# A change to a kernel

A Trainium2 kernel in raw Bass. Each change is traced through the code before it is run; then its result is given, and at the end why.

## The inputs

From the reference program:

~~~python
kernel_name = 'mk_adaln_d1_jaxref_r8_2682d9'
_drawn_inputs = setup_inputs
def setup_inputs(seed: int=0):
    np.random.seed(seed)
    _w = jnp.asarray
    def _L0_attn_setup():
        import jax, jax.numpy as jnp
        import numpy as np
        DIM_IN, DIM_K, DIM_V, NH = (128, 128, 128, 16)
        DK, DV = (DIM_K // NH, DIM_V // NH)
        key = jax.random.key(seed)
        kx, kq, kk, kv = jax.random.split(key, 4)
        x = jax.random.normal(kx, (4, 256, DIM_IN), dtype=jnp.float32)
        Wq = jax.random.normal(kq, (DIM_K, DIM_IN), dtype=jnp.float32) / np.sqrt(DIM_IN)
        Wk = jax.random.normal(kk, (DK, DIM_IN), dtype=jnp.float32) / np.sqrt(DIM_IN)
        Wv = jax.random.normal(kv, (DV, DIM_IN), dtype=jnp.float32) / np.sqrt(DIM_IN)
        return {'x': x, 'Wq': Wq, 'Wk': Wk, 'Wv': Wv}
    _L0_attn_in = _L0_attn_setup()
    def _L0_ffn_setup():
        import jax, jax.numpy as jnp
        import numpy as np
        TOP_K = 2
        key = jax.random.key(seed)
        ks = jax.random.split(key, 6)
        B, T, H, E, F = (2, 256, 128, 8, 512)
        s = 0.02
        return {'hidden_states': jax.random.normal(ks[0], (B, T, H), dtype=jnp.float32), 'router_w': jax.random.normal(ks[1], (E, H), dtype=jnp.float32) * s, 'w1': jax.random.normal(ks[2], (E, F, H), dtype=jnp.float32) * s, 'b1': jax.random.normal(ks[3], (E, F), dtype=jnp.float32) * s, 'w2': jax.random.normal(ks[4], (E, H, F), dtype=jnp.float32) * s, 'b2': jax.random.normal(ks[5], (E, H), dtype=jnp.float32) * s}
    _L0_ffn_in = _L0_ffn_setup()
    _L0_c = _w((lambda *s: np.random.randn(*s).astype(np.float32) * 0.05)(8, 128))
    _L0_wmod = _w((lambda *s: np.random.randn(*s).astype(np.float32) * 0.05)(128, 6 * 128) * 128 ** (-0.5))
    _d = {'L0_attn_x': _L0_attn_in['x'], 'L0_attn_Wq': _L0_attn_in['Wq'], 'L0_attn_Wk': _L0_attn_in['Wk'], 'L0_attn_Wv': _L0_attn_in['Wv'], 'L0_ffn_router_w': _L0_ffn_in['router_w'], 'L0_ffn_w1': _L0_ffn_in['w1'], 'L0_ffn_b1': _L0_ffn_in['b1'], 'L0_ffn_w2': _L0_ffn_in['w2'], 'L0_ffn_b2': _L0_ffn_in['b2'], 'L0_c': _L0_c, 'L0_wmod': _L0_wmod}
    _x0 = _d['L0_attn_x']
    _d['L0_attn_x'] = jax.random.normal(jax.random.fold_in(jax.random.key(seed), 1), (8, 512, 128), dtype=_x0.dtype)
    del _x0
    return _d
def setup_inputs(seed=0):
    import zlib
    import numpy as np
    out = dict(_drawn_inputs(seed))
    spreads = {}
    factors = {'L0_ffn_router_w': 6.366,
     'L0_ffn_w1': 6.052,
     'L0_ffn_b1': 8.0,
     'L0_ffn_w2': 5.951,
     'L0_ffn_b2': 8.0}
    for name, (base, spread) in spreads.items():
        noise = np.random.default_rng([zlib.crc32(name.encode()), seed]).standard_normal(out[name].shape)
        drawn = base * np.exp(spread * noise) if base else spread * noise
        out[name] = jnp.asarray(drawn.astype(out[name].dtype))
    for name, factor in factors.items():
        out[name] = (out[name] * factor).astype(out[name].dtype)
    return out
~~~

## The kernel

This version passes the check below. Parts that the changes do not touch are left out, as marked.

~~~python
import math
import concourse.bass as bass
from concourse import mybir
from contextlib import ExitStack
FP32 = mybir.dt.float32
BF16 = mybir.dt.bfloat16
I32 = mybir.dt.int32
ALU = mybir.AluOpType
ACT = mybir.ActivationFunctionType
AX = mybir.AxisListType
B, S, D = 8, 512, 128
NH, DK = 16, 8
T = S // 128
# ... lines 14 to 16 left out
TS = 128
CHUNK = (6, 2)
NTILES = (2 * B * S + E * (TS - 1)) // TS
FULL = -(-(2 * CHUNK[0] * S - E * (TS - 1)) // TS)
TOUCHED = (2 * CHUNK[0] * S + E * (TS - 1)) // TS
TILES = [FULL, NTILES - FULL]
CAP = B * S + TS
LISTS = 2 * E
ROW = D + 16
G = 4
NG = NH // G
SCALE = DK ** -0.5
EPS = 1e-5
QUAD = 32
CONSTS = 4 * 128 + E + NT + 1
KEYS = slice(2 * DK, 3 * DK)
START = 64
SEMAPHORES = """
    xn_done xT_done hT_done proj_done hi_done rest_done mid_done lo_done v_set v_copied ring_full ring_used ring_copied
    score_done exp_done pv_done att_out xn2_done rows_own top_own slot_own meta_own begun to_set share_done
# ... lines 37 to 46 left out
class Chain:
    def __init__(self, eng, sem, at=0, passed=None):
        self.eng, self.sem, self.at, self.passed = eng, sem, at, passed
    def link(self, ins):
        ins.then_inc(self.sem, 1)
        self.at = self.at + 1
        self.eng.wait_ge(self.sem, START + self.at)
# ... lines 54 to 60 left out
def adaln_block(nc, x, wq_t, wkv_t, router_t, w1_t, b1_t, w2_t, b2, c_t, wmod, constants, shift_rows, fill_rows, out):
    q_parts = nc.dram_tensor("q_parts", (B, 3, DK, NH, S), BF16, kind="Internal").ap()
    k_parts = nc.dram_tensor("k_parts", (B, 128, 3, 128), BF16, kind="Internal").ap()
    v_cols = nc.dram_tensor("v_cols", (B, 128, T * QUAD), FP32, kind="Internal").ap()
    h_sorted = nc.dram_tensor("h_sorted", (E * CAP + E * TS, ROW), FP32, kind="Internal").ap()
    y_rows = nc.dram_tensor("y_rows", (2 * B * S + 2 * E * TS, D), FP32, kind="Internal").ap()
    out_rows = out.rearrange("b s d -> (b s) d")
    ctx = ExitStack()
    with ctx:
# ... lines 70 to 75 left out
        ident, before, ones = (consts[:, 128 * n:128 * (n + 1)] for n in range(3))
# ... lines 77 to 79 left out
        wkv = sb("wkv", [D, QUAD])
        rw = sb("rw", [D, QUAD])
# ... lines 82 to 93 left out
        ps = ctx.enter_context(nc.psum_tensor("ps", [128, 8 * 512], FP32))
        def bank(n, count=1):
            return ps[:, 512 * n:512 * (n + count)]
        Q = [sb(f"Q{p}", [128, NH, S], BF16) for p in (0, 1)]
        K = [sb(f"K{p}", [128, 2, S], BF16) for p in (0, 1)]
        V = [sb(f"V{p}", [128, T, QUAD]) for p in (0, 1)]
# ... lines 100 to 112 left out
        def load_operands(eng, b, p, loaded, begin=0, end=3):
            for blk in range(begin, end):
                rows = slice(QUAD * blk, QUAD * blk + 3 * DK)
                eng.dma_start(Q[p][rows, :, :].rearrange("p h t -> p (h t)"),
                              q_parts[b, blk].rearrange("d h t -> d (h t)")[:, None, :].to_broadcast([DK, 3, NH * S])
                              ).then_inc(loaded[p], 16)
                for n in (0, 1):
                    eng.dma_start(K[p][rows, n, :].rearrange("p (q t) -> p q t", q=T),
                                  k_parts[b].rearrange("(q c) i t -> c i q t", q=T)[KEYS].rearrange("c i q t -> (c i) q t")
                                  ).then_inc(loaded[p], 16)
            if begin == 0:
                eng.dma_start(V[p][:].rearrange("p t c -> p (t c)"), v_cols[b]).then_inc(loaded[p], 16)
# ... lines 125 to 138 left out
        with nc.Block() as block:
# ... lines 140 to 150 left out
            def _(eng):
                rows = x.rearrange("b (t p) d -> p (b t) d", p=128)
                for c in range(XC // 2):
                    these = slice(c * NT // XC, (c + 1) * NT // XC)
# ... lines 155 to 166 left out
        P = [sb(f"P{p}", [128, G, S]) for p in (0, 1)]
        EARLIER, MIDDLE, LATER = slice(0, NT // XC), slice(NT // XC, NT // 2), slice(NT // 2, NT)
        def carved(tensor, order, at, *shape):
            flat = tensor[:].rearrange(order)
            flat = flat if flat.dtype == FP32 else flat.bitcast(FP32)
            part = flat[:, at:at + math.prod(shape)]
# ... lines 173 to 178 left out
        SETS, SET = 6, 3 * (S + 128)
        all_parts = sb("parts", [D, SETS * SET], BF16)
        q_part = [all_parts[:, SET * n:SET * n + 3 * S].rearrange("d (i s) -> d i s", i=3) for n in range(SETS)]
        kv_part = [all_parts[:, SET * n + 3 * S:SET * (n + 1)].rearrange("d (i s) -> d i s", i=3) for n in range(SETS)]
        vcol = [sb(f"vcol{n}", [128, T, QUAD]) for n in range(SETS)]
        stored = [sem(f"stored{n}") for n in range(SETS)]
        STORES = 3 * 16
        xn = [carved(P[0], in_P, 512 * p, T, D) for p in (0, 1)]
        hT = [carved(P[0], in_P, 1024 + 512 * p, S) for p in (0, 1)]
        rest = [carved(P[1], in_P, 1024 * p, 2, S) for p in (0, 1)]
# ... lines 189 to 191 left out
        kv = [carved(P[1], in_P, 1024 * p + 640, 128) for p in (0, 1)]
        QUERIES, KEYS_VALUES = 0, 1
        IN_TURN = (KEYS_VALUES, QUERIES)
        WIDE = (S, 128)
# ... lines 196 to 203 left out
        def projected(b, n):
            return bank(front(b) + 1 + n)[:, 0:WIDE[n]]
# ... lines 206 to 226 left out
        def prepare_sync(eng):
            rows = x.rearrange("b (t p) d -> p (b t) d", p=128)
            for c in range(XC // 2, XC):
                these = slice(c * NT // XC, (c + 1) * NT // XC)
# ... lines 231 to 233 left out
            for p in (0, 1):
                for blk in range(3):
                    eng.dma_start(K[p][QUAD * blk + 24:QUAD * blk + 32, 1, :], shift_rows).then_inc(rows_loaded, 16)
# ... lines 237 to 246 left out
        def prepare_gpsimd(eng):
            for operand in (rw, K[0], K[1]):
# ... lines 249 to 272 left out
        def quarters_of(operand, quarters):
            words = operand[:].bitcast(FP32).rearrange("p h t -> p (h t)")
            return [words[:, n * NH * S // 8:(n + 1) * NH * S // 8] for n in quarters]
        def prepare_scalar(eng):
            def clear(p, quarters):
                for part in quarters_of(Q[p], quarters):
# ... lines 279 to 281 left out
            def modulate(b):
                eng.wait_ge(xT_done, START + b + 1)
                eng.wait_ge(proj_done, START + b - 1)
                nc.scalar.activation(hT[b % 2], bank(front(b)), ACT.Identity, bias=mod_T[:, 0, b:b + 1],
                                     scale=mod_T[:, 1, b:b + 1]).then_inc(hT_done, 1)
            def hi(b):
                eng.wait_ge(proj_done, START + b + 1)
                eng.wait_ge(vt_done, START + b - 1)
                nc.scalar.copy(kv[b % 2], projected(b, KEYS_VALUES)).then_inc(kv_out, 1)
                eng.wait_ge(stored[b % SETS], START + b // SETS * STORES)
                for n in IN_TURN:
                    nc.scalar.copy(part(b, n, 0), projected(b, n)).then_inc(hi_done, 1)
            def mid(b):
                for order, n in enumerate(IN_TURN):
                    eng.wait_ge(rest_done, START + b * 2 + order + 1)
                    nc.scalar.copy(part(b, n, 1), rest_of(b, n)).then_inc(mid_done, 1)
# ... lines 298 to 306 left out
            nc.scalar.copy(mod_T[:], bank(7)[:, 0:6 * B].rearrange("p (k b) -> p k b", k=6)).then_inc(mod_out, 1)
# ... lines 308 to 324 left out
        def prepare_vector(eng):
            def take(b):
# ... lines 327 to 343 left out
                eng.tensor_copy(vcol[k][:, :, 0:DK],
                                bank(front(b) + 3)[:, 0:T * QUAD].rearrange("p (t c) -> p t c", t=T)[:, :, 0:DK]).then_inc(v_copied, 1)
# ... lines 346 to 376 left out
        def prepare_tensor(eng):
            def turn_rows(b):
# ... lines 379 to 382 left out
                for t in range(T):
                    ins = eng.transpose(bank(front(b))[:, 128 * t:128 * (t + 1)], xn[b % 2][:, t, :], ident)
                ins.then_inc(xT_done, 1)
            def project(b):
# ... lines 387 to 389 left out
                for q in range(T):
                    ins = eng.matmul(projected(b, KEYS_VALUES)[QUAD * q:QUAD * (q + 1), :], wkv[:], hT[b % 2][:, 128 * q:128 * (q + 1)],
                                     start=True, stop=True, tile_position=(0, QUAD * q))
                ins.then_inc(proj_done, 1)
            def turn_values(b):
                eng.wait_ge(kv_out, START + b + 1)
                eng.wait_ge(v_copied, START + b - 1)
                eng.transpose(bank(front(b) + 3)[:, 0:128], kv[b % 2], ident).then_inc(vt_done, 1)
            eng.wait_ge(c_loaded, START + 32)
            eng.wait_ge(silu_done, START + 1)
            for k in range(6):
                ins = eng.matmul(bank(7)[:, k * B:(k + 1) * B], wm[:, D * k:D * (k + 1)], siluT[:], start=True, stop=True)
            ins.then_inc(col_done, 1)
# ... lines 403 to 418 left out
        neg_max = [sb(f"neg_max{p}", [128, G * T]) for p in (0, 1)]
        neg_max_T = [sb(f"neg_max_T{p}", [G * T, 128]) for p in (0, 1)]
        max_rest = [sb(f"max_rest{p}", [G * T, 128]) for p in (0, 1)]
        max_parts = [sb(f"max_parts{p}", [G * T, 3, 128], BF16) for p in (0, 1)]
        att_u = [sb(f"att_u{p}", [128, S]) for p in (0, 1)]
        recip = [sb(f"recip{p}", [128, T, NH]) for p in (0, 1)]
        sums_T = [sb(f"sums_T{p}", [NH, S]) for p in (0, 1)]
        gated = sb("gated", [128, T, D])
        xn2 = [carved(diag, in_diag, 512 * p, T, D) for p in (0, 1)]
        hT2 = carved(diag, in_diag, 1024, S)
        hs = [carved(diag, in_diag, 1536 + T * ROW * p, T, ROW) for p in (0, 1)]
        heads_T = [carved(diag, in_diag, 1536 + 2 * T * ROW + S * p, S) for p in (0, 1)]
# ... lines 431 to 436 left out
        above = carved(diag, in_diag, 1536 + 2 * T * ROW + 2 * S, T * E * E).rearrange("p (t e f) -> p t e f", t=T, e=E)
# ... lines 438 to 459 left out
        XD, YD, HD, UD = 8, 16, 5, 3
# ... lines 461 to 464 left out
        w1_now = [carved(all_parts, in_parts, HELD * p, F + FC + D) for p in range(HD - 1)] + [carved(P[1], in_P, fifth, F + FC + D)]
        hid = [carved(all_parts, in_parts, HELD * p + 644, FC, TS) for p in range(HD - 1)] + [carved(P[1], in_P, fifth + 644, FC, TS)]
        xsT = [carved(all_parts, in_parts, HELD * p + 1156, TS) for p in range(HD - 1)] + [carved(P[1], in_P, fifth + 1156, TS)]
        ys = [carved(P[0], in_P, D * p, D) for p in range(YD)]
        masked = carved(P[1], in_P, 0, NT, E)
        CD = 4
        y = [carved(Q[p // 2], in_Q, 2048 * (p % 2), T, 2, D) for p in range(CD)]
        first = [carved(Q[p // 2], in_Q, 2048 * (p % 2) + 1024, T, D) for p in range(CD)]
        res = [carved(Q[p // 2], in_Q, 2048 * (p % 2) + 1536, T, D) for p in range(CD)]
        RING = 3
        REGROUPS = (G + 1) * 16
        GROUPS = B * NG
# ... lines 477 to 489 left out
        def top_ops(end):
            return sum(8 + (1 if b in ON_DVE else 3) for b in range(end))
        ring_full, ring_used, ring_copied, score_done, exp_done, pv_done, att_out = (
            sem(n) for n in ("ring_full", "ring_used", "ring_copied", "score_done", "exp_done", "pv_done", "att_out"))
        max_split, x1_own, var2_done, rstd2_own, xn2_done, rows_own, top_own, slot_own, meta_own, begun = (
            sem(n) for n in ("max_split", "x1_own", "var2_done", "rstd2_own", "xn2_done", "rows_own", "top_own", "slot_own",
                             "meta_own", "begun"))
        shift_loaded = [sem(f"shift_loaded{p}") for p in (0, 1)]
        regrouped = [sem(f"regrouped{p}") for p in (0, 1)]
        routed = [sem(f"routed{p}") for p in (0, 1)]
        spare_filled, filled = sem("spare_filled"), sem("filled")
        tile_loaded = [sem(f"tile_loaded{p}") for p in range(XD)]
        scattered = [sem(f"scattered{p}") for p in range(YD)]
        to_set, w_copied, xsT_done, xsT_out, up_done, gelu_done, down_done, y_out, share_done, weight_own = (
            sem(n) for n in ("to_set", "w_copied", "xsT_done", "xsT_out", "up_done", "gelu_done", "down_done", "y_out", "share_done",
                             "weight_own"))
        first_done, mix_own, sum_done = sem("first_done"), sem("mix_own"), sem("sum_done")
        recip_done, lower_set, gap_own = sem("recip_done"), sem("lower_set"), sem("gap_own")
        y_loaded = [sem(f"y_loaded{p}") for p in range(CD)]
        out_stored = [sem(f"out_stored{p}") for p in range(CD)]
# ... lines 510 to 516 stand in the diff
            return slice(g % NG * G, g % NG * G + G)
        def tokens_of(b):
            return slice(b * T, (b + 1) * T)
        def batch_at(g, n):
            b = (g - n) // NG - 1
            return b if (g - n) % NG == 0 and 0 <= b < B else None
        TURN_LATE, LOGITS_LATE = (GROUPS - 1, 1, 1), (GROUPS - 1, 2, 3)
        def ring_order():
            units = [("maximum", 0, n // G, n % G) for n in range(G * T)] + [("maxima turned", 0)]
            units += [("maximum", 1, n // G, n % G) for n in range(G * T)]
            for g in range(GROUPS):
                for s in range(T):
                    for j in range(G):
                        if g + 2 < GROUPS:
                            units.append(("maximum", g + 2, s, j))
                        if s == 0 and j == 1 and g + 1 < GROUPS:
                            units.append(("maxima turned", g + 1))
                        if s == 1 and j == 3 and batch_at(g, 1) is not None:
                            units.append(("heads turned", batch_at(g, 1)))
                        if s == 3 and j == 3 and batch_at(g, 3) in IN_LOOP:
# ... lines 537 to 556 left out
        DOWN_BANK = [6, 7]
        def ring_bank(*unit):
            return bank(LATE_BANK) if unit in LATE_UNITS else bank(4 + RING_AT[unit] % RING)
# ... lines 560 to 573 left out
        def add_attention(eng, b, parts=(0, 1, 2)):
# ... lines 575 to 585 left out
        def variance(eng, b, parts=(0, 1)):
# ... lines 587 to 611 left out
        def rows(eng, b, parts=(0, 1)):
# ... lines 613 to 684 left out
        def full_tiles(eng):
# ... lines 686 to 703 left out
            assert own.at == META_RUNS
        def first_list(eng):
# ... lines 706 to 712 left out
            assert own.at == META_FIRST
        def lists_begun(eng):
# ... lines 715 to 723 left out
            assert own.at == META_SPLIT
        def other_tiles(eng, part):
            own = Chain(eng, meta_own, META_SPLIT + sum(META_PARTS[:part]))
            most, n, these = B * T, TILES[1], slice(TILES[0], NTILES)
# ... lines 728 to 757 left out
            assert own.at == META_SPLIT + sum(META_PARTS[:part + 1])
# ... lines 759 to 763 left out
        def late_loads(eng, b):
# ... lines 765 to 767 left out
            for t in range(T):
                at = b * 2 * S + t * 2 * 128
                eng.dma_start(y[b % CD][:, t, :, :], y_rows[at:at + 2 * 128, :].rearrange("(p n) d -> p n d", n=2)
                              ).then_inc(late_loaded[(b - CHUNK[0]) * T + t], 16)
        def late_store(eng, k):
            b, t, p = late_place(2 * k)
            eng.wait_ge(tail_sum, START + CHUNK[0] - MIXED + k + 1)
            at = b * S + t * 128
            eng.dma_start(out_rows[at:at + 256, :].rearrange("(t p) d -> p t d", p=128), res[p][:, t:t + 2, :]).then_inc(out_stored[p], 16)
        AHEAD, TURNS, UPS = 4, 4, 2
        MIXED = 3
        ROUTE_SEVENTH_AT = {2: 0, 5: 1, 14: 2, 17: 3}
        ROUTE_LAST_AT = {26: 0, 27: 1, 29: 2, 31: 3}
        FILL_AT = {FULL - 3: range(0, 3), FULL - 2: range(3, 6), FULL - 1: range(6, E)}
        COMBINE_AT = {TOUCHED + 6 + 3 * b: b for b in range(MIXED)}
        LOAD_Y_AT = {TOUCHED + 9: (0,), TOUCHED + 10: (1,), TOUCHED + 12: (2,), TOUCHED + 14: (3,)}
        with nc.Block() as block:
            @block.sync
            def _(eng):
                def shift(g):
                    eng.wait_ge(max_split, START + (g + 1) * 4)
                    for blk in range(3):
                        at = QUAD * blk + 24
# ... lines 791 to 797 stand in the diff
                        at = (m * G + j) * DK
                        eng.dma_start(heads_T[b % 2][at:at + DK, :], att_u[g % 2][QUAD * j:QUAD * j + DK, :]).then_inc(regrouped[g % 2], 16)
                    eng.dma_start(sums_T[b % 2][m * G:(m + 1) * G, :], att_u[g % 2][DK:128:QUAD, :]).then_inc(regrouped[g % 2], 16)
                def fill(experts):
                    eng.wait_ge(meta_own, START + META_SPLIT + 1)
                    for e in experts:
                        at = eng.value_load(fill_at[0:1, e:e + 1], min_val=0, max_val=E * CAP - TS)
                        eng.dma_start(h_sorted[bass.ds(at, TS), :], fill_rows[TS * e:TS * (e + 1), :]).then_inc(filled, 16)
                def load_tile(t):
                    if t == 0:
                        eng.wait_ge(meta_own, START + META_FIRST)
                        for p in (0, 1):
                            eng.wait_ge(routed[p], CHUNK[0] // 2 * (2 * T * 16))
                    if t == TILES[0]:
                        eng.wait_ge(meta_own, START + META_ALL)
                        eng.wait_ge(filled, START + E * 16)
                        eng.wait_ge(spare_filled, START + 16)
                        for p in (0, 1):
                            eng.wait_ge(routed[p], B // 2 * (2 * T * 16))
                    if t >= XD:
                        eng.wait_ge(to_set, START + t - XD + 1)
                    at = eng.value_load(tile_row[0:1, t:t + 1], min_val=0, max_val=E * CAP + (E - 1) * TS)
                    eng.dma_start(xs[t % XD][:], h_sorted[bass.ds(at, TS), :]).then_inc(tile_loaded[t % XD], 16)
                def load_y(b):
# ... lines 822 to 824 left out
                    if b >= CD:
                        eng.wait_ge(mix_own, START + mix_ops(b - CD + 1))
                    eng.dma_start(y[b % CD], y_rows[b * 2 * S:(b + 1) * 2 * S, :].rearrange("(t p n) d -> p t n d", p=128, n=2)
                                  ).then_inc(y_loaded[b % CD], 16)
                def store(b):
                    if b < MIXED:
                        eng.wait_ge(sum_done, START + (b + 1) * T)
                    else:
                        eng.wait_ge(tail_sum, START + b - MIXED + 1)
                    eng.dma_start(out_rows[b * S:(b + 1) * S, :].rearrange("(t p) d -> p t d", p=128), res[b % CD]).then_inc(out_stored[b % CD], 16)
                prepare_sync(eng)
                shift(0)
                for k in range(SETS):
                    eng.wait_ge(stored[k], START + tiles_at(k, SETS, B) * STORES)
                eng.wait_ge(cleared, START + 8)
                load_operands(eng, 1, 1, batch_loaded, 0, 3)
                eng.wait_ge(row_out, START + B)
                eng.dma_start(h_sorted[E * CAP:, :], fill_rows[E * TS:, :]).then_inc(spare_filled, 16)
                for g in range(GROUPS):
# ... lines 844 to 850 stand in the diff
                    if g + 1 < GROUPS:
                        shift(g + 1)
                    if g == GROUPS - 2:
                        regroup(g - 1)
                    if refill:
                        load_operands(eng, b, b % 2, batch_loaded, 1, 3)
                regroup(GROUPS - 2)
                for t in range(NTILES):
                    load_tile(t)
                    if t == XD - 2:
                        regroup(GROUPS - 1)
                    if t in FILL_AT:
                        fill(FILL_AT[t])
                    for b in LOAD_Y_AT.get(t, ()):
                        load_y(b)
                load_y(4)
                store(0)
                load_y(5)
                for b in range(1, MIXED + 1):
# ... lines 870 to 878 left out
            def _(eng):
                def maximum(g, s, j):
                    if g % NG == 0 and s == 0 and j == 0:
                        eng.wait_ge(batch_loaded[buffer_of(g)], START + (g // NG // 2 + 1) * (16 * LOADS))
                    unit = ("maximum", g, s, j)
                    wait_free(eng, *unit)
                    for q in range(128 // QUAD):
                        at = 128 * s + QUAD * q
                        ins = eng.matmul(ring_bank(*unit)[QUAD * q:QUAD * (q + 1), :], Q[buffer_of(g)][:, g % NG * G + j, at:at + QUAD],
                                         K[buffer_of(g)][:, 0, :], start=True, stop=True, tile_position=(0, QUAD * q))
                    ins.then_inc(ring_full, 1)
                def sums_turned(eng, b, to):
                    for t in range(T):
                        ins = eng.transpose(to[:, NH * t:NH * (t + 1)], sums_T[b % 2][:, 128 * t:128 * (t + 1)], ident[0:NH, 0:NH])
                    return ins
                def turn_maxima(g):
                    wait_taken(eng, "maximum", g, T - 1, G - 1)
                    b = batch_at(g - 1, 1)
                    if b is not None:
                        for p in (0, 1):
                            eng.wait_ge(regrouped[p], START + (b + 1) * (NG // 2) * REGROUPS)
                    wait_free(eng, "maxima turned", g)
                    if b is not None:
# ... lines 902 to 925 stand in the diff
                        eng.wait_ge(regrouped[p], START + (b + 1) * (NG // 2) * REGROUPS)
                    wait_free(eng, "sums turned", b)
                    sums_turned(eng, b, ring_bank("sums turned", b)).then_inc(ring_full, 1)
                def turn_heads(b):
                    wait_free(eng, "heads turned", b)
                    for t in range(T):
                        ins = eng.transpose(ring_bank("heads turned", b)[:, 128 * t:128 * (t + 1)],
                                            heads_T[b % 2][:, 128 * t:128 * (t + 1)], ident)
                    ins.then_inc(ring_full, 1)
                def modulation_row(b):
                    if b == 0:
                        eng.wait_ge(rest_done, START + B * 2)
                        eng.wait_ge(v_copied, START + B)
                    if b >= 4:
                        eng.wait_ge(row_out, START + b - 3)
                    eng.wait_ge(diag_done, START + b // 2 + 1)
                    eng.matmul(bank(b % 4), ones, diag[:, b, :, :].rearrange("p k d -> p (k d)"), start=True, stop=True).then_inc(row_done, 1)
                def turn_batch(b):
                    eng.wait_ge(rows_own, START + (b + 1) * ROWS_OPS)
                    wait_free(eng, "rows turned", b)
                    for t in range(T):
                        ins = eng.transpose(ring_bank("rows turned", b)[:, 128 * t:128 * (t + 1)], hs[b % 2][:, t, 0:D], ident)
                    ins.then_inc(ring_full, 1)
                def logits(b):
                    wait_taken(eng, "rows turned", b)
                    wait_free(eng, "logits", b)
                    for t in range(T):
                        ins = eng.matmul(ring_bank("logits", b)[:, E * t:E * (t + 1)], hT2[:, 128 * t:128 * (t + 1)], rw[:, 0:E],
                                         start=True, stop=True)
                    ins.then_inc(ring_full, 1)
# ... lines 956 to 961 left out
                def turn_rows(t):
# ... lines 963 to 965 left out
                    eng.transpose(bank(TURN_BANK[t % 2])[:, 0:TS], xs[t % XD][:, 0:D], ident).then_inc(xsT_done, 1)
                def up(t):
# ... lines 968 to 971 left out
                    for c in range(FC):
                        ins = eng.matmul(bank(t % UD)[:, TS * c:TS * (c + 1)], w1_now[t % HD][:, 128 * c:128 * (c + 1)], xsT[t % HD],
                                         start=True, stop=True)
                    ins.then_inc(up_done, 1)
                def down(t):
# ... lines 977 to 980 left out
                    for c in range(FC):
                        ins = eng.matmul(bank(DOWN_BANK[t % 2])[:, 0:D], hid[t % HD][:, c, :], W2[:, bass.ds(e, 1), c, :].rearrange("p a d -> p (a d)"),
                                         start=(c == 0), stop=(c == FC - 1))
                    ins.then_inc(down_done, 1)
# ... lines 985 to 987 left out
                for g in (0, 1):
                    for n in range(G * T):
                        b = g * (G * T) + n - 5
                        if b >= 0 and b % 3 == 0 and b // 3 < B:
                            modulation_row(b // 3)
                        maximum(g, n // G, n % G)
                    if g == 0:
                        turn_maxima(0)
                eng.wait_ge(row_out, START + B)
                eng.wait_ge(rows_loaded, START + 7 * 16)
                for g in range(GROUPS):
                    for s in range(T):
                        for j in range(G):
                            if g + 2 < GROUPS:
                                maximum(g + 2, s, j)
                            if j % 2 == 0:
                                scores(g, s, j // 2)
                            if s == 1 and j == 3 and batch_at(g, 1) is not None:
                                turn_heads(batch_at(g, 1))
                            if s == 3 and j == 3 and batch_at(g, 3) in IN_LOOP:
                                turn_batch(batch_at(g, 3))
                            if (g, s, j) == TURN_LATE:
                                turn_batch(LAST - 1)
                            if (g, s, j) == LOGITS_LATE:
                                logits(LAST - 1)
                            if s == 1 and j == 3 and batch_at(g, 4) is not None:
# ... lines 1014 to 1026 stand in the diff
                eng.wait_ge(meta_own, START + META_FIRST)
                turn_rows(0)
                for t in range(1, TURNS):
                    turn_rows(t)
                    if t <= UPS:
                        up(t - 1)
                    if t == 1:
                        ranks(LAST - 1)
                for t in range(NTILES):
                    if t + TURNS < NTILES:
                        turn_rows(t + TURNS)
# ... lines 1038 to 1044 stand in the diff
                    if t == 1:
                        turn_sums(LAST)
                    if t == 3:
                        turn_heads(LAST)
                    if t == 16:
                        turn_batch(LAST)
                    if t == 17:
                        logits(LAST)
                    if t == 22:
# ... lines 1054 to 1069 stand in the diff
                    if b >= 2:
                        eng.wait_ge(rows_own, START + (b - 1) * ROWS_OPS)
                    for t in tokens:
                        n = b * T + t
                        nc.scalar.activation(xn2[b % 2][:, t, :], X[:, n, :], ACT.Identity, bias=shift2[:, n:n + 1],
                                             scale=rstd2[:, n:n + 1]).then_inc(xn2_done, 1)
                def copy_sums(b, turned):
                    if b >= 2:
                        eng.wait_ge(recip_done, START + b - 1)
                    return nc.scalar.copy(sums[b % 2][:].rearrange("p t h -> p (t h)"), turned)
                def maxima_out(g):
                    wait_full(eng, "maxima turned", g)
                    if g >= 2:
                        eng.wait_ge(max_split, START + (g - 1) * 4)
                    b = batch_at(g - 1, 1)
                    if b is not None:
                        copy_sums(b, ring_bank("maxima turned", g)[:, 128:128 + T * NH])
                    nc.scalar.copy(neg_max_T[g % 2][:], ring_bank("maxima turned", g)[0:G * T, 0:128]).then_inc(ring_copied, 1)
                def sums_out(b):
                    wait_full(eng, "sums turned", b)
                    copy_sums(b, ring_bank("sums turned", b)[:, 0:T * NH]).then_inc(ring_copied, 1)
                def heads_out(b):
# ... lines 1092 to 1094 left out
                    nc.scalar.copy(att[b % 2][:].rearrange("p t d -> p (t d)"), ring_bank("heads turned", b)).then_inc(ring_copied, 1)
                def turned(b):
                    wait_full(eng, "rows turned", b)
                    nc.scalar.copy(hT2, ring_bank("rows turned", b)).then_inc(ring_copied, 1)
                def logits_out(b):
                    wait_full(eng, "logits", b)
                    nc.scalar.copy(lg[:, tokens_of(b), :].rearrange("p t e -> p (t e)"), ring_bank("logits", b)[:, 0:T * E]).then_inc(ring_copied, 1)
                def ranks_out(b):
# ... lines 1103 to 1105 left out
                    nc.scalar.copy(rk[b % 2][:].rearrange("p a t e -> p (a t e)"), ring_bank("ranks", b)[:, 0:2 * T * E]).then_inc(ring_copied, 1)
                def gelu(t):
# ... lines 1108 to 1110 left out
                    for c in range(FC):
                        nc.scalar.activation(hid[t % HD][:, c, :], bank(t % UD)[:, TS * c:TS * (c + 1)], ACT.Gelu,
                                             bias=w1_now[t % HD][:, F + c:F + c + 1]).then_inc(gelu_done, 1)
                def first_rows(b):
# ... lines 1115 to 1118 left out
                    for t in range(T):
                        nc.scalar.activation(first[b % CD][:, t, :], y[b % CD][:, t, 0, :], ACT.Copy,
                                             scale=weight[:, b * T + t, 0:1]).then_inc(first_done, 1)
                prepare_scalar(eng)
                nc.scalar.preload_act_table(ACT.Exp)
                for b in range(B):
                    if b == 4:
                        maxima_out(0)
                    eng.wait_ge(row_done, START + b + 1)
                    nc.scalar.copy(mod_row[:, b, :, :].rearrange("p k d -> p (k d)"), bank(b % 4)).then_inc(row_out, 1)
                for g in range(GROUPS):
                    for s in range(T):
                        for u in range(2):
                            if s == 2 and u == 0 and batch_at(g, 1) is not None:
                                heads_out(batch_at(g, 1))
                            if s == 0 and u == 0 and batch_at(g, 4) is not None:
                                turned(batch_at(g, 4))
                            if s == 2 and u == 0 and batch_at(g, 4) is not None:
                                logits_out(batch_at(g, 4))
                            if s == 2 and u == 0 and batch_at(g, 5) is not None:
                                ranks_out(batch_at(g, 5))
                            if (g, s, u) == (GROUPS - 1, 2, 0):
                                turned(LAST - 1)
# ... lines 1142 to 1156 stand in the diff
                    if t == 0:
                        ranks_out(LAST - 1)
                    if t == 3:
                        sums_out(LAST)
                    if t == 5:
                        heads_out(LAST)
                    if t == 18:
                        turned(LAST)
                    if t == 19:
                        logits_out(LAST)
                    if t == 24:
                        ranks_out(LAST)
                    if t == 48:
                        nc.scalar.preload_act_table(ACT.Exp)
                        eng.wait_ge(gap_own, START + GAP_OPS)
                        nc.scalar.activation(share[:], gap[:], ACT.Exp, bias=zero[:]).then_inc(share_done, 1)
                        nc.scalar.preload_act_table(ACT.Gelu)
                    if t in COMBINE_AT:
                        first_rows(COMBINE_AT[t])
# ... lines 1176 to 1178 left out
                for n in range(PIECES):
                    b, t, p = late_place(n)
                    eng.wait_ge(late_loaded[n], START + 16)
                    nc.scalar.activation(first[p][:, t, :], y[p][:, t, 0, :], ACT.Copy,
# ... lines 1183 to 1186 left out
            def _(eng):
# ... lines 1188 to 1191 left out
                def take_sums(b):
                    if b < LAST:
                        wait_taken(eng, "maxima turned", (b + 1) * NG + 2)
# ... lines 1195 to 1215 left out
                def transposed(t):
# ... lines 1217 to 1219 left out
                    eng.tensor_copy(xsT[t % HD], bank(TURN_BANK[t % 2])[:, 0:TS]).then_inc(xsT_out, 1)
# ... lines 1221 to 1225 left out
                def results(t):
# ... lines 1227 to 1229 left out
                    eng.tensor_tensor(ys[t % YD], bank(DOWN_BANK[t % 2])[:, 0:D], w1_now[t % HD][:, F + FC:], ALU.add).then_inc(y_out, 1)
# ... lines 1231 to 1235 left out
                def mix(b):
# ... lines 1237 to 1239 left out
                    for t in range(T):
                        eng.wait_ge(first_done, START + b * T + t + 1)
                        eng.scalar_tensor_tensor(res[p][:, t, :], y[p][:, t, 1, :], weight[:, b * T + t, 1:2],
                                                 first[p][:, t, :], ALU.mult, ALU.add).then_inc(mix_own, 1)
# ... lines 1244 to 1251 left out
                def late_weigh(n):
# ... lines 1253 to 1256 left out
                    eng.scalar_tensor_tensor(res[p][:, t, :], y[p][:, t, 1, :], weight[:, b * T + t, 1:2],
                                             first[p][:, t, :], ALU.mult, ALU.add).then_inc(mix_own, 1)
# ... lines 1259 to 1271 left out
                for g in (0, 1):
                    for n in range(G * T):
                        take_maximum(g, n // G, n % G)
                for g in range(GROUPS):
                    if g == GROUPS - 2:
# ... lines 1277 to 1285 left out
                    if g == GROUPS - 1:
                        eng.wait_ge(experts_loaded, START + 4 * 16)
                        eng.wait_ge(meta_own, START + META_FIRST)
                        for t in range(AHEAD):
                            weights(t)
                        lists_begun(eng)
                        top_two(Chain(eng, top_own, top_ops(LAST - 1)), LAST - 1)
                    for s in range(T):
                        for j in range(G):
                            if g + 2 < GROUPS:
                                take_maximum(g + 2, s, j)
                            if s == 2 and j == 1 and batch_at(g, 1) is not None:
                                take_sums(batch_at(g, 1))
                            if s == 1 and batch_at(g, 2) in IN_LOOP:
                                stats(batch_at(g, 2), j)
                for t in range(TURNS):
                    transposed(t)
                chosen_by = Chain(eng, top_own, top_ops(LAST))
                placed_first, placed_by = Chain(eng, slot_own, slot_ops(LAST - 1)), Chain(eng, slot_own, slot_ops(LAST))
                for t in range(NTILES):
                    if t + TURNS < NTILES:
                        transposed(t + TURNS)
# ... lines 1308 to 1314 stand in the diff
                    if t == 0:
                        slots(placed_first, LAST - 1, (0,))
                    if t == 1:
                        slots(placed_first, LAST - 1, (1, 2))
                    if t == 3:
                        take_sums(LAST)
                    if 5 <= t < 8:
                        add_attention(eng, LAST, (t - 5,))
                    if t == 8:
                        for n in range(T):
                            stats(LAST, n)
                    if t in (9, 10):
                        variance(eng, LAST, (t - 9,))
                    if t == 13:
                        normalized(LAST)
                    if t in (14, 15):
                        rows(eng, LAST, (t - 14,))
                    if 18 <= t < 22:
                        top_two(chosen_by, LAST, (t - 18,))
# ... lines 1334 to 1359 left out
            def _(eng):
# ... lines 1361 to 1384 left out
                for g in range(GROUPS):
                    if g + 1 < GROUPS:
# ... lines 1387 to 1426 left out
def kernel(L0_attn_x, L0_attn_Wq, L0_attn_Wk, L0_attn_Wv, L0_ffn_router_w, L0_ffn_w1, L0_ffn_b1, L0_ffn_w2, L0_ffn_b2,
# ... lines 1428 to 1435 left out
    shift_rows = np.zeros((DK, S), ml_dtypes.bfloat16)
    shift_rows[0] = 1
    wkv_t = np.zeros((D, QUAD), np.float32)
# ... lines 1439 to 1449 left out
    fill_rows[:, D] = 2 * B * S - 1 + np.arange(2 * E * TS)
# ... lines 1451 to 1468 left out
    out = nc.dram_tensor("out", (B, S, D), FP32, kind="ExternalOutput").ap()
# ... lines 1470 to 1472 left out
~~~

## The check

Each version is built for the chip and then run in the instruction-level simulator with its race detector on. The run must end, and the outputs must be finite and agree with the reference within bounds. A version can fail by a data race, a semaphore race, a deadlock, NaN or inf, wrong values, a read of memory that it has not written, or a refusal by the build. The simulator fills memory that was never written with NaN and refuses most reads of bytes that still belong to an earlier tile.

## Change 1, to the kernel above

~~~diff
--- before.py
+++ after.py
@@ -510,7 +510,7 @@
         PIECES = CHUNK[1] * T
         tail_sum = sem("tail_sum")
         late_loaded = [sem(f"late_loaded{n}") for n in range(PIECES)]
-        LAST = B - 1
+        LAST, HALF = B - 1, S // 2
         def buffer_of(g):
             return g // NG % 2
         def heads_of(g):
@@ -791,7 +791,7 @@
                         eng.dma_start(Q[buffer_of(g)][at:at + 1, heads_of(g), :], max_parts[g % 2][:, blk, :]).then_inc(shift_loaded[g % 2], 16)
                 def regroup(g):
                     b, m = g // NG, g % NG
-                    eng.wait_ge(att_out, START + g + 1)
+                    eng.wait_ge(att_out, START + (g + 1) * 2)
                     if m == 0 and b >= 2:
                         wait_full(eng, "heads turned", b - 2)
                     for j in range(G):
@@ -844,7 +844,7 @@
                     b = g // NG + 1
                     refill = g % NG == 0 and 2 <= b < B
                     if refill:
-                        eng.wait_ge(pv_done, START + g * T)
+                        eng.wait_ge(pv_done, START + g * T * 2)
                         load_operands(eng, b, b % 2, batch_loaded, 0, 1)
                     if 0 < g < GROUPS - 2:
                         regroup(g - 1)
@@ -902,24 +902,27 @@
                         sums_turned(eng, b, ring_bank("maxima turned", g)[:, 128:])
                     eng.transpose(ring_bank("maxima turned", g)[0:G * T, 0:128], neg_max[g % 2][:], ident).then_inc(ring_full, 1)
                 def scores(g, s, u):
-                    p = buffer_of(g)
+                    p, some = buffer_of(g), slice(HALF * u, HALF * (u + 1))
                     if s == 0 and u == 0:
                         eng.wait_ge(shift_loaded[g % 2], START + (g // 2 + 1) * 48)
                     if g > 0 or s > 0:
                         eng.wait_ge(exp_done, START + (g * T + s) * 2 + u - 1)
                     for j in range(2):
+                        first = g % NG * G + 2 * j
                         for q in range(128 // QUAD):
                             at = 128 * s + QUAD * q
-                            ins = eng.matmul(bank(2 * u + j)[QUAD * q:QUAD * (q + 1), :], K[p][:, 1, at:at + QUAD],
-                                             Q[p][:, g % NG * G + 2 * u + j, :], start=True, stop=True, tile_position=(0, QUAD * q))
+                            to = bank(2 * u + j)[QUAD * q:QUAD * (q + 1), :].rearrange("p (j t) -> p j t", j=2)
+                            ins = eng.matmul(to, K[p][:, 1, at:at + QUAD], Q[p][:, first:first + 2, some], start=True, stop=True,
+                                             tile_position=(0, QUAD * q))
                     ins.then_inc(score_done, 1)
-                def values(g, s):
+                def values(g, s, u):
+                    some = slice(HALF * u, HALF * (u + 1))
                     if s == 0 and g > 0:
-                        eng.wait_ge(att_out, START + g)
-                    eng.wait_ge(exp_done, START + (g * T + s) * 2 + 2)
+                        eng.wait_ge(att_out, START + (g - 1) * 2 + u + 1)
+                    eng.wait_ge(exp_done, START + (g * T + s) * 2 + u + 1)
                     for j in range(G):
-                        ins = eng.matmul(bank(7)[QUAD * j:QUAD * (j + 1), :], V[buffer_of(g)][:, s, :], P[s % 2][:, j, :],
-                                         start=(s == 0), stop=(s == T - 1), tile_position=(0, QUAD * j))
+                        ins = eng.matmul(bank(7)[QUAD * j:QUAD * (j + 1), some], V[buffer_of(g)][:, s, :], P[s % 2][:, j, some],
+                                         start=(s == 0 and u == 0), stop=(s == T - 1), tile_position=(0, QUAD * j))
                     ins.then_inc(pv_done, 1)
                 def turn_sums(b):
                     for p in (0, 1):
@@ -1014,13 +1017,14 @@
                                 logits(batch_at(g, 4))
                             if s == 1 and j == 3 and batch_at(g, 5) is not None:
                                 ranks(batch_at(g, 5))
-                            if s > 0 and j == G - 1:
-                                values(g, s - 1)
-                            if s == 0 and j == 1 and g > 0:
-                                values(g - 1, T - 1)
+                            if j % 2 == 1 and s > 0:
+                                values(g, s - 1, j // 2)
+                            if j % 2 == 1 and s == 0 and g > 0:
+                                values(g - 1, T - 1, j // 2)
                             if s == 0 and j == 1 and g + 1 < GROUPS:
                                 turn_maxima(g + 1)
-                values(GROUPS - 1, T - 1)
+                for u in range(2):
+                    values(GROUPS - 1, T - 1, u)
                 eng.wait_ge(experts_loaded, START + 4 * 16)
                 eng.wait_ge(ring_used, START + len(USED_AT))
                 eng.wait_ge(ring_copied, START + COPIED_AT["ranks", LAST - 1])
@@ -1038,7 +1042,7 @@
                     if t + UPS < NTILES:
                         up(t + UPS)
                     if t == 0:
-                        eng.wait_ge(att_out, START + GROUPS)
+                        eng.wait_ge(att_out, START + GROUPS * 2)
                     if t == TILES[0]:
                         eng.wait_ge(meta_own, START + META_ALL)
                     down(t)
@@ -1054,16 +1058,18 @@
                         ranks(LAST)
             @block.scalar
             def _(eng):
-                def out_of_bank(g):
-                    eng.wait_ge(pv_done, START + (g + 1) * T)
+                def out_of_bank(g, u):
+                    some = slice(HALF * u, HALF * (u + 1))
+                    eng.wait_ge(pv_done, START + (g * T + T - 1) * 2 + u + 1)
                     if g >= 2:
                         eng.wait_ge(regrouped[g % 2], START + g // 2 * REGROUPS)
-                    nc.scalar.copy(att_u[g % 2][:], bank(7)).then_inc(att_out, 1)
+                    nc.scalar.copy(att_u[g % 2][:, some], bank(7)[:, some]).then_inc(att_out, 1)
                 def exponentials(g, s, u):
-                    if u == 0 and g * T + s >= 2:
-                        eng.wait_ge(pv_done, START + g * T + s - 1)
-                    eng.wait_ge(score_done, START + (g * T + s) * 2 + u + 1)
-                    nc.scalar.activation(P[s % 2][:, 2 * u:2 * u + 2, :], bank(2 * u, 2).rearrange("p (j t) -> p j t", j=2),
+                    n = g * T + s
+                    if n >= 2:
+                        eng.wait_ge(pv_done, START + (n - 2) * 2 + u + 1)
+                    eng.wait_ge(score_done, START + n * 2 + u + 1)
+                    nc.scalar.activation(P[s % 2][:, :, HALF * u:HALF * (u + 1)], bank(2 * u, 2).rearrange("p (j t) -> p j t", j=G),
                                          ACT.Exp, bias=zero[:], scale=SCALE).then_inc(exp_done, 1)
                 def normalize_rows(b, tokens):
                     eng.wait_ge(rstd2_own, START + (b + 1) * NEWTON_OPS)
@@ -1142,15 +1148,16 @@
                             if (g, s, u) == (GROUPS - 1, 3, 1):
                                 logits_out(LAST - 1)
                             exponentials(g, s, u)
-                            if s == 0 and u == 0 and g > 0:
-                                out_of_bank(g - 1)
+                            if s == 0 and g > 0:
+                                out_of_bank(g - 1, u)
                             if s == 0 and u == 0 and g + 1 < GROUPS:
                                 maxima_out(g + 1)
                             if s == 0 and u == 1 and batch_at(g, 3) in IN_LOOP:
                                 normalize_rows(batch_at(g, 3), (0, 1))
                             if s == 1 and u == 0 and batch_at(g, 3) in IN_LOOP:
                                 normalize_rows(batch_at(g, 3), (2, 3))
-                out_of_bank(GROUPS - 1)
+                for u in range(2):
+                    out_of_bank(GROUPS - 1, u)
                 nc.scalar.preload_act_table(ACT.Gelu)
                 for t in range(NTILES):
                     gelu(t)
@@ -1308,7 +1315,7 @@
                     if t + AHEAD == TILES[0]:
                         eng.wait_ge(meta_own, START + META_ALL)
                     if t == 0:
-                        eng.wait_ge(att_out, START + GROUPS)
+                        eng.wait_ge(att_out, START + GROUPS * 2)
                     if t + AHEAD < NTILES:
                         weights(t + AHEAD)
                     results(t)
~~~

### Trace

1. Hunks in order.
 - `LAST, HALF = B - 1, S // 2`: new constant, HALF = 256.
 - `regroup`: `att_out` wait becomes (g+1)*2.
 - refill: `pv_done` wait becomes g*T*2.
 - `scores`: banks 0 to 3 now hold two heads by 256 tokens each; u selects tokens.
 - `values`: gains u and writes 256 columns of bank 7; new start flag, `att_out` and `exp_done` waits.
 - PE main loop: `values` split over j = 1 and j = 3; tail runs u = 0, 1.
 - PE tiles: `att_out` wait becomes GROUPS*2.
 - `out_of_bank`: gains u and copies half of bank 7 to half of `att_u`.
 - `exponentials`: writes P over four heads and half the tokens; `pv_done` wait per half.
 - ACT loop: `out_of_bank(g - 1, u)` after each of the two exponentials of s = 0.
 - DVE tiles: `att_out` wait becomes GROUPS*2.

2. Layout of scores. For u = 0, j = 0 the moving operand is `Q[p][:, first:first + 2, some]`, 2 x 256 = 512 columns, into bank 0 as (j t). j = 1 puts heads 2 and 3 in bank 1. The read `bank(2 * u, 2).rearrange("p (j t) -> p j t", j=G)` gives 4 x 256, heads 0 to 3 in order, into `P[s % 2][:, :, 0:256]`. One bank per matmul, 512 columns: legal. The local name `first` hides the outer list only within `scores`, which does not use that list. The layout agrees.

3. Counts on `exp_done`. With n = g*T+s, `exponentials(n, u)` brings it to 2n+u+1. `scores(n, u)` waits 2n+u-1, which is exponential (n-1, u), the last reader of banks 2u and 2u+1. `values(n, u)` waits 2n+u+1, its own half of P. Both fit.

4. Counts on `pv_done`. PE issues (n,0), then (n,1), bringing it to 2n+1 and 2n+2. Exponential (n, u) rewrites P[s%2] half u and waits 2(n-2)+u+1, exactly values (n-2, u). For n = 2, u = 1 that is 2. The refill wait at g = 4 is 32, all values of groups 0 to 3. `out_of_bank(g, u)` waits (4g+3)*2+u+1, the last values of its half. All fit.

5. Does the start flag lose partial sums? For g = 0: values(0,0) starts and clears the bits of the whole bank in quadrant j, and writes columns 0:256. values(0,1) has no start; the bits of columns 256:512 are clear, so it overwrites. Trips s = 1 to 3 add. For the next group, (g,0,u=0) is issued after (g-1,3,u=1) on PE, and matmuls complete in program order, so no open sum is cut. Clearing bits leaves data intact, so values come out right.

6. Deadlock? In group g, s = 0, PE runs scores u=0, values(g-1,3,0), `turn_maxima(g+1)`, scores u=1, values(g-1,3,1). ACT runs exp(g,0,0), oob(g-1,0), `maxima_out`, exp(g,0,1), oob(g-1,1). Each ACT wait is on a PE item whose own waits are earlier ACT items. `turn_maxima(g+1)`, where a batch ended at group g-2, needs its regroup, which sync performs on `att_out` 2(g-1), reached during ACT's group g-1. No cycle appears. In `regroup`, the value (g+1)*2 counts both halves.

7. Bank 7 between PE and ACT. Before, one copy followed all four values and the next group's values waited for that copy. Now there are two readers interleaved with writers. Question: is values(g-1,3,1), writing bank 7 columns 256:512, ordered with oob(g-1,0), reading columns 0:256 of all 128 partitions? Take g = 1. oob(0,0) waits `pv_done` START+7, which is values(0,3,0). values(0,3,1) waits `exp_done` START+8, and exponential (0,3,1) sits on ACT before exp(1,0,0), hence before oob(0,0). Its `att_out` wait is skipped since s is 3. So neither direct wait orders the two.

8. Could another PE wait ahead of values(0,3,1) stand in? scores(1,0,1) waits (4)*2+1-1 = 8, again exponential (0,3,1). The ring units are maximum j=0, maximum j=1, maxima turned, maximum j=2, maximum j=3, with RING = 3. The body of `wait_free` is left out, but by bank reuse maximum j=3 needs the bank of maximum j=1, which DVE takes. The bank of `maxima turned`, copied by `maxima_out` after oob(0,0) on ACT, is reused only by the maximum of s=1, j=0, after values(0,3,1) has been issued. No printed line orders the pair.

9. The second pair: values(1,0,0) at s=1, j=1 waits `att_out` START + 0*2 + 0 + 1 = START+1, only oob(0,0), and `exp_done` START+9, which is exponential (1,0,0). scores(1,1,0) before it waits 9 too. The `maxima turned` reuse orders it after `maxima_out(2)`, which still precedes exp(1,0,1) and oob(0,1) on ACT. So a PE write of columns 0:256 of bank 7 may run beside oob(0,1), which reads columns 256:512.

10. Do disjoint columns make these safe? The Trainium skill's PSUM page says a TensorE write and a ScalarE read of one bank and 32-partition quadrant collide even at disjoint columns, raising an error, with wrong reads; ordering must be by bank and quadrant. Both sides cover all four quadrants. In step 7 oob(0,0) becomes ready when values(0,3,0) finishes, and PE has only a transpose, two maxima and the scores before the next write, so overlap is plausible as well as unordered.

11. Remaining places. `att_u` half writes wait on `regrouped` as before. The tail: values(31,3,1) against oob(31,0) is the same pair with nothing between on PE. The later `att_out` waits of 64 cover both copies. Left-out gpsimd lines might also count `pv_done`; that cannot be decided.

12. Weighing: arithmetic, accumulation bits and counts hold. The fault is that bank 7 is shared by PE and ACT by halves with no order between a write of one half and a read of the other, first met as group 0 ends. A PSUM bank conflict is the forecast; the doubt is whether the detector compares banks or only bytes.

Verdict before the run: it fails with a data race (chance of passing: 22 in 100).

### Result

The version failed with a data race.

~~~text
PsumBankConflict: PSUM bank conflict (core 0): PE WRITE(ps) and the earlier Activation READ(ps) both use PSUM bank 7, partitions 0-31, and nothing orders them: the earlier instruction is Activation instruction #83 and engine PE is only synchronized with Activation instructions through #81.
Prior Instruction I-12290 : ACT TensorCopy wait:S[pv_done]>=71 out=[dt.float32@att_u0_set:[[512, 128], [1, 256]]] in=[dt.float32@ps_set+3584:[[4096, 128], [1, 256]]]  update:S[att_out]++1
Current Instruction I-2480 :  PE Matmult wait:S[exp_done]>=72 out=[dt.float32@ps_set+3840:[[4096, 32], [1, 256]]] in=[dt.float32@P1_set+256:[[2048, 128], [1, 256]], dt.float32@V0_set+96:[[128, 128], [1, 32]]] start_tensor_calc=False stop_tensor_calc=True tile_size=(128, 32) tile_position=(0, 0) 
  Fil
~~~

## Trying a fix

Step 7 found it: `pv_done` 71 is the Activation's copy (0,0) at START+7, and `exp_done` 72 is PE's `values(0,3,1)` at START+8, on bank 7. The repair must order whole-bank reads and writes; step 9's reverse pair needs it too.

~~~diff
--- before.py
+++ after.py
@@ -919,5 +919,5 @@
                     some = slice(HALF * u, HALF * (u + 1))
                     if s == 0 and g > 0:
-                        eng.wait_ge(att_out, START + (g - 1) * 2 + u + 1)
+                        eng.wait_ge(att_out, START + g * 2)
                     eng.wait_ge(exp_done, START + (g * T + s) * 2 + u + 1)
                     for j in range(G):
@@ -1061,5 +1061,5 @@
                 def out_of_bank(g, u):
                     some = slice(HALF * u, HALF * (u + 1))
-                    eng.wait_ge(pv_done, START + (g * T + T - 1) * 2 + u + 1)
+                    eng.wait_ge(pv_done, START + (g + 1) * T * 2)
                     if g >= 2:
                         eng.wait_ge(regrouped[g % 2], START + g // 2 * REGROUPS)
~~~

Both copies now follow all eight `values` of their group, and the next group's first write follows both copies. The new risk is deadlock: `out_of_bank(g - 1, 0)` waits for PE's j = 3 position. The units ahead of it need only earlier exponentials and maxima, and `maxima turned` is reused later, at s = 1, so no cycle shows. Left-out waits with old counts remain the doubt. Chance of passing: 83 in 100.

The patched version stopped with an error in the simulator.

~~~text
RuntimeError: I-2480: start=False matmul into ps outside an open accumulation group in that PSUM bank (none started, already stopped, or the data belongs to another group): missing start=True?
~~~

### A second try, on top of the first

The bank conflict is no longer reported: the first fault is gone, and one that it hid shows at the same I-2480. The first message's PE line gives that matmul as `values(0,3,1)`, j = 0, with start False and stop True. `stop=(s == T - 1)` is true for both halves, while `start=(s == 0 and u == 0)` is true only for u = 0. So each quadrant has one start but two stops: `values(0,3,0)` closes the group, and `values(0,3,1)` adds outside it. Earlier u = 1 matmuls, also without start, were accepted, since the group was still open. The change's new start condition lacks its matching stop. Only u = 1 of the last trip may stop. A second start, at `values(g,0,1)`, would clear bits that the first half still needs. The other printed matmuls pair start and stop.

~~~diff
--- before.py
+++ after.py
@@ -923,5 +923,5 @@
                     for j in range(G):
                         ins = eng.matmul(bank(7)[QUAD * j:QUAD * (j + 1), some], V[buffer_of(g)][:, s, :], P[s % 2][:, j, some],
-                                         start=(s == 0 and u == 0), stop=(s == T - 1), tile_position=(0, QUAD * j))
+                                         start=(s == 0 and u == 0), stop=(s == T - 1 and u == 1), tile_position=(0, QUAD * j))
                     ins.then_inc(pv_done, 1)
                 def turn_sums(b):
~~~

Each quadrant of bank 7 now has one group per g, opened by `values(g,0,0)` and closed by `values(g,3,1)`, the last matmul there. Both copies wait for that matmul, so no read meets an open group. No count changes. What remains is a later fault in groups not yet simulated, such as a left-out wait with an old count, or a deadlock from the longer first copy wait. Chance of passing: 84 in 100.

The patched version passed the check.

The pass confirms the two waits and `stop` together; no hunk was tested alone, and the patched version was not run on a chip. The waits cure the conflict and give up the overlap between one half's write and the other's copy. The split stays. The first forecast's "need only earlier exponentials and maxima" is false: `scores` also waits for `shift_loaded`, and `turn_maxima` can wait for `regrouped`. Its `maxima turned` reuse rests on left-out lines.

## Why change 1 failed

The Trainium skill's PSUM page decides the first fault: a TensorE write and a ScalarE read of one bank and quadrant collide even at disjoint columns, and the colliding read mostly gets wrong data. Before the change, one copy waited for all four `values`, and the next group waited for that copy.

The second rule is the simulator's: in this kernel, after `stop`, a matmul there needs a new start. That page measured no effect on hardware of `last_mm`, the mark for the last matmul of a group, so the `stop` edit by itself only satisfies the simulator and should change nothing on a chip.

The trace in hindsight. The forecast was right, and steps 7 and 10 decided it. One side remark is false: step 6's "Each ACT wait is on a PE item" ignores `regrouped[g % 2]` in `out_of_bank` for g >= 2 and `max_split` in `maxima_out`; its "whose own waits are earlier ACT items" likewise ignores `shift_loaded[g % 2]`, raised by sync's DMAs, in `scores`. The finding does not depend on it.

Step 8 rested on the left-out body of `wait_free`; the first message settles that the ring gives no order here. It also settles step 12's doubt: the check compares banks, not only bytes. Steps 5 and 12 weighed the start flag and the accumulation bits but missed that `stop` came twice in a group, which the second run refused.

Step 9's second pair, values(1,0,0) against oob(0,1), was not reported; in the patched version that write waits for both copies.

To carry over. When the columns of a PSUM bank are split between TensorE writes and ScalarE or VectorE accesses, check that every write to that bank and quadrant, also of the other half, is ordered with each of those accesses. Where the halves accumulate by turns, start belongs only on the first matmul in that bank and quadrant, and stop only on the last: here the simulator refused the matmul without start that followed an earlier stop.
